# A change to a kernel

A Trainium2 kernel in raw Bass. Each change is traced through the code before it is run; then its result is given, and at the end why.

## The inputs

From the reference program:

~~~python
kernel_name = 'mk_adj_preln_d1_adj_r2_7d6f76'
_drawn_inputs = setup_inputs
def setup_inputs(seed: int=0):
    np.random.seed(seed)
    _w = jnp.asarray
    def _rec_inputs():
        import jax
        import jax.numpy as jnp
        _gk = jax.random.key(seed)
        x = -0.0005963 + 1.001 * jax.random.normal(jax.random.fold_in(_gk, 1), (64, 128, 384), jnp.float32)
        _a = jax.random.bernoulli(jax.random.fold_in(_gk, 2), 0.03125, (64, 128, 128))
        adj = _a
        return (x, adj)
    x, adj = _rec_inputs()
    def _L0_gnn_setup():
        import jax, jax.numpy as jnp
        import numpy as np
        ATT_HEAD = 12
        IN_DIM = 384
        OUT_DIM = IN_DIM // ATT_HEAD
        LEAKY_ALPHA = 0.2
        B, N = (8, 256)
        key = jax.random.key(seed)
        ks = jax.random.split(key, 8)
        feat_in = jax.random.normal(ks[0], (B, N, IN_DIM), dtype=jnp.float32)
        adj = jax.random.randint(ks[1], (B, N, N), 0, 2) > 0
        lim_W = float(np.sqrt(6.0 / (IN_DIM + OUT_DIM)))
        W = jax.random.uniform(ks[2], (ATT_HEAD, IN_DIM, OUT_DIM), minval=-lim_W, maxval=lim_W, dtype=jnp.float32)
        b = jnp.zeros((OUT_DIM,), dtype=jnp.float32)
        lim_w = float(np.sqrt(6.0 / (OUT_DIM + 1)))
        w_src = jax.random.uniform(ks[3], (ATT_HEAD, OUT_DIM, 1), minval=-lim_w, maxval=lim_w, dtype=jnp.float32)
        w_dst = jax.random.uniform(ks[4], (ATT_HEAD, OUT_DIM, 1), minval=-lim_w, maxval=lim_w, dtype=jnp.float32)
        std_H = float(np.sqrt(2.0 / (IN_DIM + IN_DIM)))
        H_w = jax.random.normal(ks[5], (IN_DIM, IN_DIM), dtype=jnp.float32) * std_H
        H_b = jax.random.normal(ks[6], (IN_DIM,), dtype=jnp.float32) * 0.01
        return {'feat_in': feat_in, 'adj': adj, 'W': W, 'b': b, 'w_src': w_src, 'w_dst': w_dst, 'H_w': H_w, 'H_b': H_b}
    _L0_gnn_all = _L0_gnn_setup()
    _L0_gnn_in = {k: v for k, v in _L0_gnn_all.items() if k in ('W', 'b', 'w_src', 'w_dst', 'H_w', 'H_b')}
    del _L0_gnn_all
    return {'x': x, 'adj': adj, 'L0_gnn_W': _L0_gnn_in['W'], 'L0_gnn_b': _L0_gnn_in['b'], 'L0_gnn_w_src': _L0_gnn_in['w_src'], 'L0_gnn_w_dst': _L0_gnn_in['w_dst'], 'L0_gnn_H_w': _L0_gnn_in['H_w'], 'L0_gnn_H_b': _L0_gnn_in['H_b']}
def setup_inputs(seed=0):
    import zlib
    import numpy as np
    out = dict(_drawn_inputs(seed))
    spreads = {'L0_gnn_b': (0.0, 0.1)}
    factors = {'L0_gnn_w_src': 3.24, 'L0_gnn_H_b': 34.149}
    for name, (base, spread) in spreads.items():
        noise = np.random.default_rng([zlib.crc32(name.encode()), seed]).standard_normal(out[name].shape)
        drawn = base * np.exp(spread * noise) if base else spread * noise
        out[name] = jnp.asarray(drawn.astype(out[name].dtype))
    for name, factor in factors.items():
        out[name] = (out[name] * factor).astype(out[name].dtype)
    return out
~~~

## The kernel

This version passes the check below. Parts that the changes do not touch are left out, as marked.

~~~python
from contextlib import ExitStack
import concourse.bass as bass
from concourse import mybir
F32 = mybir.dt.float32
BF16 = mybir.dt.bfloat16
F16 = mybir.dt.float16
ALU = mybir.AluOpType
ACT = mybir.ActivationFunctionType
AX = mybir.AxisListType
P = 128
NB = 64
D = 384
H = 12
E = D // H
KC = D // P
DG = 4
# ... lines 17 to 23 stand in the diff
UNITS = H // UG
SLOTS = 9
NK = 4 * H
EXW = NK + 1
W_, Q_, R_, U_ = (slice(i * H, (i + 1) * H) for i in range(4))
WS = 64.0
CAP = 1e13
DEG = -200.0
def build(nc, x, adjT, W, b, w_src, w_dst, HwT, H_b, out):
    with ExitStack() as ctx:
        def sb(name, shape, dt=F32):
            return ctx.enter_context(nc.sbuf_tensor(name, shape, dt))
        def bank(name):
            return ctx.enter_context(nc.psum_tensor(name, [P, 512], F32))
        def sem(name):
            return ctx.enter_context(nc.semaphore(name))
        W_sb = sb("W_sb", [P, 2, KC, D])
        W_hi = sb("W_hi", [P, 2, KC, D], F16)
        W_lo = sb("W_lo", [P, 2, KC, D], F16)
        ident = sb("ident", [P, P])
        ident_bf = sb("ident_bf", [P, P], BF16)
        ones_bf = sb("ones_bf", [P, P], BF16)
        deg_bf = sb("deg_bf", [P, 1], BF16)
        head_rows = sb("head_rows", [P, UG])
        minus_half = sb("minus_half", [P, 1])
        minus_one = sb("minus_one", [P, 1])
        dst_cols = sb("dst_cols", [P, KC * H])
        src_cols = sb("src_cols", [P, KC * H])
        proj = sb("proj", [P, KC, NK])
        BW = NK + 2 * D
        bias_row = sb("bias_row", [1, BW])
        bias_rest = sb("bias_rest", [1, BW])
        bias_part = sb("bias_part", [1, 3, BW], BF16)
        bias_tab = sb("bias_tab", [P, BW], BF16)
        warm = sb("warm", [P, 1])
        dst_row = sb("dst_row", [1, D])
        b_row = sb("b_row", [1, E])
        D_row = sb("D_row", [1, H])
        x_in = sb("x_in", [P, RING, D])
        adj_in = sb("adj_in", [P, RING, P], adjT.dtype)
        adj_bf = sb("adj_bf", [P, RING, P], BF16)
        adj_m = sb("adj_m", [P, RING, P])
        bn6 = sb("bn6", [P, 2, 6])
        mv = sb("mv", [P, RING, 2])
        veps = sb("veps", [P, RING, 1])
        rstd = sb("rstd", [P, RING, 1])
        nbias = sb("nbias", [P, RING, 1])
        h = sb("h", [P, RING, D])
        xh = sb("xh", [P, RING, D])
        hT_hi = sb("hT_hi", [P, 2, D], F16)
        hT_lo = sb("hT_lo", [P, 2, D], F16)
        th = sb("th", [P, 2, D])
        thT = sb("thT", [P, 2, D])
        gate = sb("gate", [P, RING, D])
        ex = sb("ex", [P, RING, EXW])
        uhv = sb("uhv", [P, RING, H * (E + 1)])
        Ew = sb("Ew", [P, UNITS, UG * P])
        rden = sb("rden", [P, H])
        f1 = sb("f1", [P, 2, D])
        ef = sb("ef", [P, 2, D])
        o_sb = sb("o_sb", [P, RING, D])
        rest = sb("rest", [P, 3, GB * H])
        parts = sb("parts", [P, 3, 3, GB * H], BF16)
        ind12 = sb("ind12", [P, GB * H], BF16)
        vtab = sb("vtab", [P, GB * P], BF16)
        rtab = sb("rtab", [P, GB * P], BF16)
        vT = sb("vT", [P, 2, UG, GB * P], BF16)
        rT = sb("rT", [P, 2, GB * P], BF16)
        ps_T = bank("ps_T")
        ps_hv = [bank("ps_hv0"), bank("ps_hv1")]
        ps_g = bank("ps_g")
        ps_m = bank("ps_m")
        ps_X = [bank("ps_X0"), bank("ps_X1")]
        ps_o = bank("ps_o")
        deg_ps = ps_m[:, P:P + GB * P]
        tab_ps = deg_ps.bitcast(BF16)
        pool_passed = sem("pool_passed")
        dve_passed = sem("dve_passed")
        sp_passed = sem("sp_passed")
        x_here = [sem("x_here0"), sem("x_here1")]
# ... lines 104 to 114 left out
        bn_done = sem("bn_done")
        stats_done = sem("stats_done")
        pool_step = sem("pool_step")
        norm_ready = sem("norm_ready")
        h_ready = sem("h_ready")
        xh_ready = sem("xh_ready")
        hT_made = sem("hT_made")
        hi_ready = sem("hi_ready")
        lo_ready = sem("lo_ready")
        w_hi_ready = sem("w_hi_ready")
        w_lo_ready = sem("w_lo_ready")
        hv_made = sem("hv_made")
        th_ready = sem("th_ready")
        gate_made = sem("gate_made")
        gate_ready = sem("gate_ready")
        thT_made = sem("thT_made")
        thT_ready = sem("thT_ready")
        sd_made = sem("sd_made")
        ex_ready = sem("ex_ready")
        hvb_made = sem("hvb_made")
        uhv_ready = sem("uhv_ready")
        ucol_ready = sem("ucol_ready")
        adj_cast = sem("adj_cast")
        deg_made = sem("deg_made")
        adj_ready = sem("adj_ready")
        r_capped = sem("r_capped")
        r_ready = sem("r_ready")
        tab_step = sem("tab_step")
        tab_ready = sem("tab_ready")
        tabT_made = sem("tabT_made")
        tabT_ready = sem("tabT_ready")
        X_made = sem("X_made")
        E_ready = sem("E_ready")
        o_made = sem("o_made")
        den_ready = sem("den_ready")
        f_ready = sem("f_ready")
        ef_ready = sem("ef_ready")
        mix_step = sem("mix_step")
# ... lines 153 to 158 stand in the diff
            eng.sem_inc(passed, 1)
# ... lines 160 to 174 stand in the diff
        NQ = NB // DG
        block = ctx.enter_context(nc.Block())
        @block.sync
        def _(sp):
            def load(q, par, n):
                need(sp, xh_ready, n - RING)
                if not isinstance(q, int):
                    settle(sp, sp_passed)
                need(sp, adj_cast, (q - 1) * (DG // GB))
                if not isinstance(q, int):
                    settle(sp, sp_passed)
                g = slice(par * DG, par * DG + DG)
                sp.dma_start(x_in[:, g, :], x_v[q]).then_inc(x_here[par], 16)
                sp.dma_start(adj_in[:, g, :], a_v[q]).then_inc(adj_here[par], 16)
            def store(q, par, n):
                sp.wait_ge(o_ready, n)
                settle(sp, sp_passed)
                g = slice(par * DG, par * DG + DG)
                sp.dma_start(o_v[q], o_sb[:, g, :]).then_inc(stored[par], 16)
            load(0, 0, DG)
            for t in range(KC):
                sp.dma_start(W_sb[:, 0, t, :], W[t * P:(t + 1) * P, :]).then_inc(weights_here, 16)
                sp.dma_start(W_sb[:, 1, t, :], HwT[t * P:(t + 1) * P, :]).then_inc(weights_here, 16)
            load(1, 1, 2 * DG)
            sp.wait_ge(bias_parts, 1)
            for p in range(3):
                sp.dma_start(bias_tab[p:p + 1, :], bias_part[:, p, :]).then_inc(biases_here, 16)
            load(2, 0, 3 * DG)
            load(3, 1, 4 * DG)
            with sp.Fori(0, NQ // 2 - 2) as it:
                for par in range(2):
                    store(it * 2 + par, par, (it * 2 + par + 1) * DG)
                    load(it * 2 + par + 4, par, (it * 2 + par + 5) * DG)
            for q in range(NQ - 4, NQ):
                store(q, q % 2, (q + 1) * DG)
            for par in range(2):
                sp.wait_ge(stored[par], 16 * (NQ // 2))
        @block.gpsimd
        def _(pool):
            pool.memset(minus_half[:, :], -0.5).then_inc(const_step, 1)
            pool.memset(ident[:, :], 0.0).then_inc(const_step, 1)
            pool.wait_ge(const_step, 2)
            pool.affine_select(out=ident[:, :], in_=ident[:, :], compare_op=ALU.not_equal, fill=1.0, base=0,
                               pattern=[[-1, P]], channel_multiplier=1).then_inc(idents, 1)
            pool.wait_ge(idents, 1)
# ... lines 220 to 227 stand in the diff
                    need(pool, o_made, (n - RING) * UNITS)
                    settle(pool, pool_passed)
                    pool.tensor_scalar(uhv[:, rl, E:H * (E + 1):E + 1], ex[:, rl, U_], WS, 0.0, ALU.mult,
# ... lines 231 to 247 stand in the diff
                    g = slice(par * GB, par * GB + GB)
                    pool.wait_ge(adj_here[(k + 1) // DG % 2], (it + (k + 1) // RING + 1) * 16)
                    need(pool, adj_ready, q + 1 - GR)
# ... lines 251 to 260 stand in the diff
                def kinds(t):
                    return t.rearrange("p k (b a) -> p k b a", b=GB)
                steps = [q * 4]
                def step(ins):
                    ins.then_inc(tab_step, 1)
                    steps[0] = steps[0] + 1
                    pool.wait_ge(tab_step, steps[0])
                    settle(pool, pool_passed)
                pool.wait_ge(r_ready, q + 1)
                need(pool, tabT_made, q)
                settle(pool, pool_passed)
                for kd in range(3):
                    last = pool.tensor_copy(kinds(parts[:, 0])[:, kd], exg[:, kd])
                step(last)
                for kd in range(3):
                    last = pool.tensor_tensor(kinds(rest)[:, kd], exg[:, kd], kinds(parts[:, 0])[:, kd],
                                              ALU.subtract)
                step(last)
                step(pool.tensor_copy(parts[:, 1], rest[:, :, :]))
                pool.tensor_copy(ind12[:, :].rearrange("p (b a) -> p b a", b=GB),
                                 ex[:, g, NK:NK + 1].broadcast_to((P, GB, H)))
                step(pool.tensor_tensor(parts[:, 2], rest[:, :, :], parts[:, 1], ALU.subtract))
                def table(t):
                    return t[:, :].rearrange("p (c s) -> p c s", s=32)[:, :, 0:UG * SLOTS]\
                        .rearrange("p c (m s) -> p c m s", m=UG)
                def one(p, kd, count):
                    return parts[:, p, kd, :].rearrange("p (c m o) -> p c m o", m=UG, o=1)\
                        .broadcast_to((P, GB * UNITS, UG, count))
                def many(kd, count):
                    return parts[:, 0:count, kd, :].rearrange("p s (c m) -> p c m s", m=UG)
                V, R = table(vtab), table(rtab)
                W, Q, Rr = range(3)
                pool.tensor_copy(V[:, :, :, 0:3], one(0, W, 3))
                pool.tensor_copy(V[:, :, :, 3:5], one(1, W, 2))
                pool.tensor_copy(V[:, :, :, 5:6], one(2, W, 1))
                pool.tensor_copy(V[:, :, :, 6:9], many(Q, 3))
                pool.tensor_copy(R[:, :, :, 0:3], many(Rr, 3))
                pool.tensor_copy(R[:, :, :, 3:5], many(Rr, 2))
                pool.tensor_copy(R[:, :, :, 5:6], one(0, Rr, 1))
                pool.tensor_copy(R[:, :, :, 6:9], ind12[:, :].rearrange("p (c m o) -> p c m o", m=UG, o=1)
                                 .broadcast_to((P, GB * UNITS, UG, 3))).then_inc(tab_ready, 1)
            every_slot(pool, slot)
        @block.scalar
# ... lines 304 to 351 stand in the diff
            act.wait_ge(zeroed, 2)
            for m in range(4):
                for cols, w in ((dst_cols, w_dst), (src_cols, w_src)):
                    act.dma_start(cols[E * m:E * m + E, m:m + 33:16],
                                  w.rearrange("(c m) e o -> m e (c o)", m=4)[m],
                                  allow_slow_non_contiguous=True).then_inc(proj_here, 16)
            act.wait_ge(const_step, 2)
            act.activation(warm[:, :], minus_half[:, :], ACT.Exp)
            def halve():
                act.wait_ge(weights_here, 32 * KC)
                for w in range(2):
                    for c in range(KC):
                        act.mul(W_hi[:, w, c, :], W_sb[:, w, c, :], WS).then_inc(w_hi_ready, 1)
                act.wait_ge(consts, 3)
            every_slot(act, slot, {0: halve})
        @block.vector
        def _(dve):
            dve.memset(dst_cols[:, :], 0.0).then_inc(zeroed, 1)
            dve.memset(src_cols[:, :], 0.0).then_inc(zeroed, 1)
            dve.memset(bias_tab[:, :], 0.0)
            dve.memset(ones_bf[:, :], 1.0)
            dve.memset(minus_one[:, :], -1.0)
            dve.memset(vtab[:, :], 0.0)
            dve.memset(rtab[:, :], 0.0)
            dve.memset(deg_bf[:, :], DEG).then_inc(consts, 1)
            def setup():
                dve.wait_ge(idents, 2)
                iv = ident[:, :].rearrange("p (g s) -> p g s", s=32)
                for m in range(UG):
                    last = dve.tensor_reduce(head_rows[:, m:m + 1], iv[:, :, SLOTS * m:SLOTS * m + SLOTS],
                                             AX.XY, ALU.add)
                last.then_inc(consts, 1)
                dve.wait_ge(rows_here, 48)
                dve.tensor_scalar(bias_row[:, NK:NK + D], bias_row[:, NK:NK + D], WS, None, ALU.mult)
                dve.tensor_reduce(D_row[:, :], dst_row[:, :].rearrange("p (a e) -> p a e", e=E), AX.X, ALU.add,
                                  apply_absolute_value=True).then_inc(bias_parts_step, 1)
                dve.tensor_scalar(bias_row[:, NK + D:BW].rearrange("p (a e) -> p a e", e=E),
                                  b_row[:, :].rearrange("p (o e) -> p o e", o=1).broadcast_to((1, H, E)),
                                  1.0, WS, ALU.add, ALU.mult)
                dve.wait_ge(bias_parts_step, 1)
                for cols, scale in ((W_, 1.0 - LEAKY), (Q_, 1.0), (R_, LEAKY - 1.0), (U_, -1.0)):
                    last = dve.tensor_scalar(bias_row[:, cols], D_row[:, :], scale, None, ALU.mult)
                last.then_inc(bias_parts_step, 1)
                dve.wait_ge(bias_parts_step, 2)
                dve.tensor_copy(bias_part[:, 0, :], bias_row[:, :]).then_inc(bias_parts_step, 1)
                dve.wait_ge(bias_parts_step, 3)
                dve.tensor_tensor(bias_rest[:, :], bias_row[:, :], bias_part[:, 0, :], ALU.subtract)\
                    .then_inc(bias_parts_step, 1)
                dve.wait_ge(bias_parts_step, 4)
                dve.tensor_copy(bias_part[:, 1, :], bias_rest[:, :]).then_inc(bias_parts_step, 1)
                dve.wait_ge(bias_parts_step, 5)
                dve.tensor_tensor(bias_part[:, 2, :], bias_rest[:, :], bias_part[:, 1, :], ALU.subtract)\
                    .then_inc(bias_parts, 1)
                dve.wait_ge(proj_here, 128)
                dv = dst_cols[:, :].rearrange("p (c a) -> p c a", a=H)
                sv = src_cols[:, :].rearrange("p (c a) -> p c a", a=H)
                for cols, w, scale in ((W_, dv, LEAKY - 1.0), (Q_, dv, -1.0), (R_, sv, LEAKY - 1.0), (U_, dv, 1.0)):
                    last = dve.tensor_scalar(proj[:, :, cols], w, scale, None, ALU.mult)
                last.then_inc(consts, 1)
            def setup_weights():
                for w in range(2):
                    for c in range(KC):
                        dve.wait_ge(w_hi_ready, KC * w + c + 1)
                        dve.scalar_tensor_tensor(out=W_lo[:, w, c, :], in0=W_sb[:, w, c, :], scalar=WS,
# ... lines 416 to 423 stand in the diff
                    out=Ew[:, u, :].rearrange("p (a i) -> p a i", a=UG),
                    in0=ps_X[u % 2][:, 0:UG * P].rearrange("p (a i) -> p a i", a=UG), scalar=1.0,
                    in1=adj_m[:, rm:rm + 1, :].broadcast_to((P, UG, P)), op0=ALU.max, op1=ALU.mult)\
# ... lines 427 to 466 stand in the diff
                    dve.wait_ge(ex_ready, n)
                    need(dve, o_made, (n - RING) * UNITS)
                    dve.tensor_tensor(
                        uhv[:, rl, :].rearrange("p (a e) -> p a e", a=H)[:, :, 0:E],
                        ps_hv[(k - 1) % 2][:, 0:D].rearrange("p (a e) -> p a e", a=H),
                        ex[:, rl, U_].rearrange("p (a o) -> p a o", o=1).broadcast_to((P, H, E)),
                        ALU.mult).then_inc(uhv_ready, 1)
                if live(c):
# ... lines 475 to 522 stand in the diff
                    last = pe.matmul(ps_X[u % 2][:, a * P:(a + 1) * P], vT[32 * u:32 * u + 32, par, a, cols],
# ... lines 524 to 541 stand in the diff
                hv, g = ps_hv[p0][:, 0:D], ps_g[:, 0:D]
                if live(n):
                    pe.wait_ge(hi_ready, n + 1)
                    need(pe, uhv_ready, n - 1)
# ... lines 546 to 596 stand in the diff
                    need(pe, adj_ready, q + 1)
                    for t, tab in enumerate((vtab, rtab)):
                        for b4 in range(GB):
                            last = pe.transpose(tab_ps[:, (t * GB + b4) * P:(t * GB + b4 + 1) * P],
                                                tab[:, b4 * P:(b4 + 1) * P], ident_bf[:, :])
                    last.then_inc(tabT_made, 1)
                if k % GB == 1 and live(n):
                    par = k // GB % GR
                    pe.wait_ge(adj_cast, it * GR + k // GB + 1)
# ... lines 606 to 632 stand in the diff
                pe.wait_ge(w_lo_ready, 2 * KC)
            pe.wait_ge(idents, 2)
            every_slot(pe, slot, {0: weights})
def kernel(x, adj, L0_gnn_W, L0_gnn_b, L0_gnn_w_src, L0_gnn_w_dst, L0_gnn_H_w, L0_gnn_H_b):
    import numpy as np
    import concourse.bacc as bacc
    from concourse.bass_utils import run_bass_kernel_spmd
    arrays = {
        "x": np.ascontiguousarray(x),
        "adjT": np.ascontiguousarray(np.transpose(adj, (0, 2, 1))),
        "W": np.ascontiguousarray(np.transpose(L0_gnn_W, (1, 0, 2))).reshape(D, D),
        "b": np.ascontiguousarray(L0_gnn_b),
        "w_src": np.ascontiguousarray(L0_gnn_w_src),
        "w_dst": np.ascontiguousarray(L0_gnn_w_dst),
        "HwT": np.ascontiguousarray(np.transpose(L0_gnn_H_w)),
        "H_b": np.ascontiguousarray(L0_gnn_H_b),
    }
    nc = bacc.Bacc("TRN2", target_bir_lowering=False, num_devices=1)
    args = [nc.dram_tensor(name, a.shape, mybir.dt.from_np(a.dtype), kind="ExternalInput").ap()
# ... lines 652 to 656 left out
~~~

## The check

Each version is built for the chip and then run in the instruction-level simulator with its race detector on. The run must end, and the outputs must be finite and agree with the reference within bounds. A version can fail by a data race, a semaphore race, a deadlock, NaN or inf, wrong values, a read of memory that it has not written, or a refusal by the build. The simulator fills memory that was never written with NaN and refuses most reads of bytes that still belong to an earlier tile.

## Change 1, to the kernel above

~~~diff
--- before.py
+++ after.py
@@ -17,7 +17,9 @@
 GB = 2
 RING = 8
 GR = RING // GB
-LAG = 3
+LAG = 4
+AHEAD = 3
+FIRST = LAG + 1
 EPS = 1e-5
 LEAKY = 0.2
 UG = 3
@@ -153,6 +155,8 @@
         o_ready = sem("o_ready")
         stored = [sem("stored0"), sem("stored1")]
         def need(eng, s, value):
+            if not isinstance(value, int):
+                assert value.min_val > 0
             if not isinstance(value, int) or value > 0:
                 eng.wait_ge(s, value)
         def settle(eng, passed):
@@ -160,15 +164,16 @@
         def live(n):
             return not isinstance(n, int) or 0 <= n < NB
         def every_slot(eng, slot, ahead={}):
-            for k in range(-2, RING):
+            turns = (NB - AHEAD - FIRST) // RING
+            for k in range(-AHEAD, RING + FIRST):
                 if k in ahead:
                     ahead[k]()
                 slot(0, k)
-            with eng.Fori(1, NB // RING - 1) as it:
-                for k in range(RING):
+            with eng.Fori(1, turns) as it:
+                for k in range(FIRST, RING + FIRST):
                     slot(it, k)
-            for k in range(RING + LAG + 1):
-                slot(NB // RING - 1, k)
+            for k in range(FIRST, NB + LAG + 1 - turns * RING):
+                slot(turns, k)
         x_v = x.rearrange("(q b) p d -> q p b d", b=DG)
         a_v = adjT.rearrange("(q b) j i -> q j b i", b=DG)
         o_v = out.rearrange("(q b) p d -> q p b d", b=DG)
@@ -220,8 +225,8 @@
             pool.tensor_copy(ident_bf[:, :], ident[:, :]).then_inc(idents, 1)
             def slot(it, k):
                 n = it * RING + k
-                n1, n2 = n + 1, n + 2
-                r1, r2 = (k + 1) % RING, (k + 2) % RING
+                n1, n2, n3 = n + 1, n + 2, n + 3
+                r2, r3 = (k + 2) % RING, (k + 3) % RING
                 if live(n - 1):
                     rl = (k - 1) % RING
                     pool.wait_ge(ex_ready, n)
@@ -231,17 +236,17 @@
                                        ALU.add).then_inc(ucol_ready, 1)
                 if k % GB == 0 and live(n - GB):
                     tables(it * GR + k // GB - 1, (k // GB - 1) % GR)
-                if live(n2):
-                    pool.wait_ge(stats_done, n2 + 1)
-                    need(pool, h_ready, n2 + 1 - RING)
+                if live(n3):
+                    pool.wait_ge(stats_done, n3 + 1)
+                    need(pool, h_ready, n3 + 1 - RING)
                     settle(pool, pool_passed)
-                    pool.tensor_scalar(veps[:, r2, :], mv[:, r2, 1:2], EPS, None, ALU.add).then_inc(pool_step, 1)
-                    pool.wait_ge(pool_step, n2 * 2 + 1)
-                    pool.tensor_tensor(rstd[:, r2, :], veps[:, r2, :], minus_half[:, :], ALU.pow)\
+                    pool.tensor_scalar(veps[:, r3, :], mv[:, r3, 1:2], EPS, None, ALU.add).then_inc(pool_step, 1)
+                    pool.wait_ge(pool_step, n3 * 2 + 1)
+                    pool.tensor_tensor(rstd[:, r3, :], veps[:, r3, :], minus_half[:, :], ALU.pow)\
                         .then_inc(pool_step, 1)
-                    pool.wait_ge(pool_step, n2 * 2 + 2)
+                    pool.wait_ge(pool_step, n3 * 2 + 2)
                     settle(pool, pool_passed)
-                    pool.tensor_scalar(nbias[:, r2, :], mv[:, r2, 0:1], rstd[:, r2, :], -1.0, ALU.mult,
+                    pool.tensor_scalar(nbias[:, r3, :], mv[:, r3, 0:1], rstd[:, r3, :], -1.0, ALU.mult,
                                        ALU.mult).then_inc(norm_ready, 1)
                 if k % GB == GB - 1 and live(n1):
                     q, par = it * GR + (k + 1) // GB, (k + 1) // GB % GR
@@ -251,10 +256,10 @@
                     need(pool, sd_made, (q + 1 - GR) * GB)
                     settle(pool, pool_passed)
                     pool.tensor_copy(adj_bf[:, g, :], adj_in[:, g, :]).then_inc(adj_cast, 1)
-                if live(n1):
-                    pool.wait_ge(h_ready, n1 + 1)
-                    need(pool, o_ready, n1 + 1 - RING)
-                    pool.tensor_tensor(xh[:, r1, :], x_in[:, r1, :], h[:, r1, :], ALU.add).then_inc(xh_ready, 1)
+                if live(n2):
+                    pool.wait_ge(h_ready, n2 + 1)
+                    need(pool, o_ready, n2 + 1 - RING)
+                    pool.tensor_tensor(xh[:, r2, :], x_in[:, r2, :], h[:, r2, :], ALU.add).then_inc(xh_ready, 1)
             def tables(q, par):
                 g = slice(par * GB, par * GB + GB)
                 exg = ex[:, g, 0:3 * H].rearrange("p b (k a) -> p k b a", k=3)
@@ -304,48 +309,48 @@
         def _(act):
             def slot(it, k):
                 n = it * RING + k
-                n1, c = n + 1, n - LAG - 1
-                r0, r1 = k % RING, (k + 1) % RING
-                if live(c):
-                    p = (k - LAG - 1) % 2
-                    act.wait_ge(f_ready, c + 1)
-                    act.activation(ef[:, p, :], f1[:, p, :], ACT.Exp, bias=minus_one[:, :]).then_inc(ef_ready, 1)
+                n1, n2, m = n + 1, n + 2, n - LAG
+                r0, r2 = k % RING, (k + 2) % RING
                 if live(n):
                     act.wait_ge(hv_made, n + 1)
                     need(act, thT_made, n - 1)
                     act.activation(th[:, k % 2, :], ps_hv[k % 2][:, 0:D], ACT.Tanh, scale=1.0 / WS)\
                         .then_inc(th_ready, 1)
                 if live(n1):
-                    act.wait_ge(norm_ready, n1 + 1)
-                    need(act, mix_step, (n1 - RING) * 3 + 2)
-                    need(act, xh_ready, n1 + 1 - RING)
-                    need(act, hT_made, n1 + 1 - RING)
-                    act.activation(h[:, r1, :], x_in[:, r1, :], ACT.Relu, bias=nbias[:, r1, :],
-                                   scale=rstd[:, r1, :]).then_inc(h_ready, 1)
+                    act.wait_ge(hT_made, n1 + 1)
+                    need(act, gate_made, n1 - 1)
+                    act.copy(hT_hi[:, (k + 1) % 2, :], ps_T[:, 0:D]).then_inc(hi_ready, 1)
+                if live(n2):
+                    act.wait_ge(norm_ready, n2 + 1)
+                    need(act, mix_step, (n2 - RING) * 3 + 2)
+                    need(act, xh_ready, n2 + 1 - RING)
+                    need(act, hT_made, n2 + 1 - RING)
+                    act.activation(h[:, r2, :], x_in[:, r2, :], ACT.Relu, bias=nbias[:, r2, :],
+                                   scale=rstd[:, r2, :]).then_inc(h_ready, 1)
+                if k % GB == 1 and live(n - 1 - GB):
+                    q, par = it * GR + k // GB - 1, (k // GB - 1) % 2
+                    act.wait_ge(tabT_made, q + 1)
+                    need(act, X_made, (q - 1) * GB * UNITS)
+                    for a in range(UG):
+                        act.mul(vT[:, par, a, :], tab_ps[:, 0:GB * P], head_rows[:, a:a + 1])
+                    act.copy(rT[:, par, :], tab_ps[:, GB * P:2 * GB * P]).then_inc(tabT_ready, 1)
                 if live(n):
                     act.wait_ge(thT_made, n + 1)
                     need(act, sd_made, n - 1)
                     act.copy(thT[:, k % 2, :], ps_T[:, 0:D]).then_inc(thT_ready, 1)
+                if live(m):
+                    p = (k - LAG) % 2
+                    act.wait_ge(f_ready, m + 1)
+                    act.activation(ef[:, p, :], f1[:, p, :], ACT.Exp, bias=minus_one[:, :]).then_inc(ef_ready, 1)
+                if live(n):
                     act.wait_ge(gate_made, n + 1)
                     need(act, mix_step, (n - RING) * 3 + 3)
                     act.activation(gate[:, r0, :], ps_g[:, 0:D], ACT.Tanh, scale=0.5 / WS).then_inc(gate_ready, 1)
-                if live(n1):
-                    act.wait_ge(hT_made, n1 + 1)
-                    need(act, gate_made, n1 - 1)
-                    act.copy(hT_hi[:, (k + 1) % 2, :], ps_T[:, 0:D]).then_inc(hi_ready, 1)
-                if live(n):
                     act.wait_ge(sd_made, n + 1)
                     need(act, tab_ready, it * GR + k // GB - GR + 1)
                     need(act, ucol_ready, n + 1 - RING)
                     need(act, uhv_ready, n + 1 - RING)
                     act.activation(ex[:, r0, :], ps_m[:, 0:EXW], ACT.Exp).then_inc(ex_ready, 1)
-                if k % GB == 0 and live(n - GB):
-                    q, par = it * GR + k // GB - 1, (k // GB - 1) % 2
-                    act.wait_ge(tabT_made, q + 1)
-                    need(act, X_made, (q - 1) * GB * UNITS)
-                    for m in range(UG):
-                        act.mul(vT[:, par, m, :], tab_ps[:, 0:GB * P], head_rows[:, m:m + 1])
-                    act.copy(rT[:, par, :], tab_ps[:, GB * P:2 * GB * P]).then_inc(tabT_ready, 1)
             act.dma_start(dst_row[:, :], w_dst.rearrange("a e o -> o (a e)")).then_inc(rows_here, 16)
             act.dma_start(b_row[:, :], b.rearrange("(o e) -> o e", o=1)).then_inc(rows_here, 16)
             act.dma_start(bias_row[:, NK:NK + D], H_b.rearrange("(o e) -> o e", o=1)).then_inc(rows_here, 16)
@@ -416,8 +421,8 @@
                                                  in1=W_hi[:, w, c, :], op0=ALU.mult, op1=ALU.subtract)\
                             .then_inc(w_lo_ready, 1)
             def weigh(it, k, u):
-                m = it * RING + k - LAG
-                rm = (k - LAG) % RING
+                m = it * RING + k
+                rm = k % RING
                 dve.wait_ge(X_made, m * UNITS + u + 1)
                 need(dve, o_made, (m - 1) * UNITS + u + 1)
                 dve.scalar_tensor_tensor(
@@ -427,40 +432,17 @@
                     .then_inc(E_ready, 1)
             def slot(it, k):
                 n = it * RING + k
-                n1, n2, m, c = n + 1, n + 2, n - LAG, n - LAG - 1
-                r2, rc, pc = (k + 2) % RING, (k - LAG - 1) % RING, (k - LAG - 1) % 2
-                ov = ps_o[:, 0:H * (E + 1)].rearrange("p (a e) -> p a e", a=H)
-                if live(c):
-                    dve.wait_ge(o_made, (c + 1) * UNITS)
-                    need(dve, f_ready, c)
-                    dve.reciprocal(rden[:, :].rearrange("p (a o) -> p a o", o=1), ov[:, :, E:E + 1])\
-                        .then_inc(den_ready, 1)
-                if live(c):
-                    dve.wait_ge(den_ready, c + 1)
-                    need(dve, o_ready, c - 1)
-                    dve.tensor_tensor(
-                        f1[:, pc, :].rearrange("p (a e) -> p a e", a=H), ov[:, :, 0:E],
-                        rden[:, :].rearrange("p (a o) -> p a o", o=1).broadcast_to((P, H, E)),
-                        ALU.mult).then_inc(f_ready, 1)
+                n1, n3, m, c = n + 1, n + 3, n - LAG, n - LAG - 1
+                r3, rc, pc, pm = (k + 3) % RING, (k - LAG - 1) % RING, (k - LAG - 1) % 2, (k - LAG) % 2
                 if k % GB == 0 and live(n - 1):
                     q, par = it * GR + k // GB - 1, (k // GB - 1) % GR
-                    g = slice(par * GB, par * GB + GB)
-                    dve.wait_ge(deg_made, q + 1)
-                    need(dve, E_ready, (q + 1 - GR) * GB * UNITS)
-                    dve.scalar_tensor_tensor(out=adj_m[:, g, :],
-                                             in0=deg_ps.rearrange("p (b i) -> p b i", b=GB),
-                                             scalar=0.0, in1=adj_bf[:, g, :], op0=ALU.is_equal, op1=ALU.add)\
-                        .then_inc(adj_ready, 1)
-                if live(n2):
-                    par = (k + 2) // DG % 2
-                    dve.wait_ge(x_here[par], (it + (k + 2) // RING + 1) * 16)
-                    need(dve, stats_done, n2 - 1)
-                    dve.bn_stats(bn6[:, k % 2, :], x_in[:, r2, :]).then_inc(bn_done, 1)
-                if live(m):
-                    if (k - LAG) % GB == 0:
-                        dve.wait_ge(adj_ready, it * GR + (k - LAG) // GB + 1)
-                    weigh(it, k, 0)
-                    weigh(it, k, 1)
+                    r = ex[:, par * GB:par * GB + GB, R_]
+                    ind = ex[:, par * GB:par * GB + GB, NK:NK + 1].broadcast_to((P, GB, H))
+                    dve.wait_ge(ex_ready, n)
+                    dve.tensor_scalar(r, r, CAP, None, ALU.min).then_inc(r_capped, 1)
+                    dve.wait_ge(r_capped, q + 1)
+                    dve.scalar_tensor_tensor(out=r, in0=ind, scalar=0.0, in1=r, op0=ALU.is_equal,
+                                             op1=ALU.mult).then_inc(r_ready, 1)
                 if live(n - 1):
                     rl = (k - 1) % RING
                     dve.wait_ge(hvb_made, n)
@@ -475,48 +457,69 @@
                     dve.wait_ge(ef_ready, c + 1)
                     dve.scalar_tensor_tensor(out=f1[:, pc, :], in0=ef[:, pc, :], scalar=1.0, in1=f1[:, pc, :],
                                              op0=ALU.min, op1=ALU.max).then_inc(mix_step, 1)
-                if live(n2):
-                    dve.wait_ge(bn_done, n2 + 1)
-                    need(dve, norm_ready, n2 + 1 - RING)
-                    settle(dve, dve_passed)
-                    dve.bn_aggr(mv[:, r2, :], bn6[:, k % 2, :]).then_inc(stats_done, 1)
+                if live(m):
+                    weigh(it, k - LAG, 2)
+                    weigh(it, k - LAG, 3)
+                if live(n3):
+                    par = (k + 3) // DG % 2
+                    dve.wait_ge(x_here[par], (it + (k + 3) // RING + 1) * 16)
+                    need(dve, stats_done, n3 - 1)
+                    dve.bn_stats(bn6[:, k % 2, :], x_in[:, r3, :]).then_inc(bn_done, 1)
                 if live(c):
                     dve.wait_ge(mix_step, c * 3 + 1)
                     dve.scalar_tensor_tensor(out=f1[:, pc, :], in0=h[:, rc, :], scalar=1.0, in1=f1[:, pc, :],
                                              op0=ALU.add, op1=ALU.subtract).then_inc(mix_step, 1)
-                if live(m):
-                    weigh(it, k, 2)
-                if live(m):
-                    weigh(it, k, 3)
+                if live(n3):
+                    dve.wait_ge(bn_done, n3 + 1)
+                    need(dve, norm_ready, n3 + 1 - RING)
+                    settle(dve, dve_passed)
+                    dve.bn_aggr(mv[:, r3, :], bn6[:, k % 2, :]).then_inc(stats_done, 1)
+                if live(n1):
+                    p1 = (k + 1) % 2
+                    dve.wait_ge(hi_ready, n1 + 1)
+                    dve.tensor_tensor(hT_lo[:, p1, :], ps_T[:, 0:D], hT_hi[:, p1, :], ALU.subtract)\
+                        .then_inc(lo_ready, 1)
                 if live(c):
                     dve.wait_ge(mix_step, c * 3 + 2)
                     dve.scalar_tensor_tensor(out=f1[:, pc, :], in0=gate[:, rc, :], scalar=1.0, in1=f1[:, pc, :],
                                              op0=ALU.add, op1=ALU.mult).then_inc(mix_step, 1)
+                if k % GB == 0 and live(n - 1):
+                    q, par = it * GR + k // GB - 1, (k // GB - 1) % GR
+                    g = slice(par * GB, par * GB + GB)
+                    dve.wait_ge(deg_made, q + 1)
+                    need(dve, E_ready, (q + 1 - GR) * GB * UNITS)
+                    dve.scalar_tensor_tensor(out=adj_m[:, g, :],
+                                             in0=deg_ps.rearrange("p (b i) -> p b i", b=GB),
+                                             scalar=0.0, in1=adj_bf[:, g, :], op0=ALU.is_equal, op1=ALU.add)\
+                        .then_inc(adj_ready, 1)
                 if live(c):
                     dve.wait_ge(mix_step, c * 3 + 3)
                     need(dve, stored[(k - LAG - 1) // DG % 2], (it + (k - LAG - 1) // RING) * 16)
                     dve.scalar_tensor_tensor(out=o_sb[:, rc, :], in0=f1[:, pc, :], scalar=-0.5,
                                              in1=xh[:, rc, :], op0=ALU.mult, op1=ALU.add).then_inc(o_ready, 1)
-                if k % GB == GB - 1 and live(n):
-                    q, par = it * GR + k // GB, k // GB % GR
-                    r = ex[:, par * GB:par * GB + GB, R_]
-                    ind = ex[:, par * GB:par * GB + GB, NK:NK + 1].broadcast_to((P, GB, H))
-                    dve.wait_ge(ex_ready, n + 1)
-                    dve.tensor_scalar(r, r, CAP, None, ALU.min).then_inc(r_capped, 1)
-                    dve.wait_ge(r_capped, q + 1)
-                    dve.scalar_tensor_tensor(out=r, in0=ind, scalar=0.0, in1=r, op0=ALU.is_equal,
-                                             op1=ALU.mult).then_inc(r_ready, 1)
-                if live(n1):
-                    p1 = (k + 1) % 2
-                    dve.wait_ge(hi_ready, n1 + 1)
-                    dve.tensor_tensor(hT_lo[:, p1, :], ps_T[:, 0:D], hT_hi[:, p1, :], ALU.subtract)\
-                        .then_inc(lo_ready, 1)
+                if live(m):
+                    ov = ps_o[:, 0:H * (E + 1)].rearrange("p (a e) -> p a e", a=H)
+                    dve.wait_ge(o_made, (m + 1) * UNITS)
+                    need(dve, f_ready, m)
+                    dve.reciprocal(rden[:, :].rearrange("p (a o) -> p a o", o=1), ov[:, :, E:E + 1])\
+                        .then_inc(den_ready, 1)
+                    dve.wait_ge(den_ready, m + 1)
+                    need(dve, o_ready, m - 1)
+                    dve.tensor_tensor(
+                        f1[:, pm, :].rearrange("p (a e) -> p a e", a=H), ov[:, :, 0:E],
+                        rden[:, :].rearrange("p (a o) -> p a o", o=1).broadcast_to((P, H, E)),
+                        ALU.mult).then_inc(f_ready, 1)
+                if live(m + 1):
+                    if (k - LAG + 1) % GB == 0:
+                        dve.wait_ge(adj_ready, it * GR + (k - LAG + 1) // GB + 1)
+                    weigh(it, k - LAG + 1, 0)
+                    weigh(it, k - LAG + 1, 1)
             every_slot(dve, slot, {-1: setup, 0: setup_weights})
         @block.tensor
         def _(pe):
             def outer(it, k, u):
-                m = it * RING + k - LAG
-                par, b4 = (k - LAG) // GB % 2, (k - LAG) % GB
+                m = it * RING + k
+                par, b4 = k // GB % 2, k % GB
                 cols = slice(b4 * P, b4 * P + P)
                 need(pe, E_ready, m * UNITS + u - 1)
                 for a in range(UG):
@@ -524,18 +527,22 @@
                                      rT[32 * u:32 * u + 32, par, cols], start=True, stop=True)
                 last.then_inc(X_made, 1)
             def attend(it, k, a):
-                m = it * RING + k - LAG
-                rm, u, pos = (k - LAG) % RING, a // UG, a % UG
+                m = it * RING + k
+                u, pos = a // UG, a % UG
                 cols = slice(a * (E + 1), (a + 1) * (E + 1))
+                if a == 0:
+                    pe.wait_ge(uhv_ready, m + 1)
+                    pe.wait_ge(ucol_ready, m + 1)
+                    need(pe, f_ready, m)
                 if pos == 0:
                     pe.wait_ge(E_ready, m * UNITS + u + 1)
-                last = pe.matmul(ps_o[:, cols], Ew[:, u, pos * P:(pos + 1) * P], uhv[:, rm, cols],
+                last = pe.matmul(ps_o[:, cols], Ew[:, u, pos * P:(pos + 1) * P], uhv[:, k % RING, cols],
                                  start=True, stop=True)
                 if pos == UG - 1:
                     last.then_inc(o_made, 1)
             def slot(it, k):
                 n = it * RING + k
-                n1, m = n + 1, n - LAG
+                n1, m, km = n + 1, n - LAG, k - LAG
                 r0, r1, p0 = k % RING, (k + 1) % RING, k % 2
                 hi = [hT_hi[:, p0, c * P:(c + 1) * P] for c in range(KC)]
                 lo = [hT_lo[:, p0, c * P:(c + 1) * P] for c in range(KC)]
@@ -546,51 +553,68 @@
                     for c in range(KC):
                         pe.matmul(hv, hi[c], W_hi[:, 0, c, :], start=(c == 0), stop=False)
                         pe.matmul(hv, hi[c], W_lo[:, 0, c, :], start=False, stop=False)
+                    pe.wait_ge(lo_ready, n + 1)
                 if live(m):
-                    if (k - LAG) % GB == 0:
-                        pe.wait_ge(tabT_ready, it * GR + (k - LAG) // GB + 1)
-                    outer(it, k, 0)
-                    outer(it, k, 1)
-                if live(n):
-                    pe.wait_ge(lo_ready, n + 1)
-                    for c in range(KC):
+                    outer(it, km, 2)
+                    outer(it, km, 3)
+                for c in range(KC):
+                    if live(n):
                         last = pe.matmul(hv, lo[c], W_hi[:, 0, c, :], start=False, stop=(c == KC - 1))
-                    last.then_inc(hv_made, 1)
+                        if c == KC - 1:
+                            last.then_inc(hv_made, 1)
+                    if live(m):
+                        attend(it, km, c)
                 if live(n):
                     need(pe, gate_ready, n)
                     pe.matmul(g, ones_bf[:, :], bias_tab[:, NK:NK + D], start=True, stop=False)
-                if live(m):
-                    pe.wait_ge(uhv_ready, m + 1)
-                    pe.wait_ge(ucol_ready, m + 1)
-                    need(pe, f_ready, m)
+                if live(n1):
+                    pe.wait_ge(h_ready, n1 + 1)
+                    need(pe, thT_ready, n)
+                    for c in range(KC):
+                        last = pe.transpose(ps_T[:, c * P:(c + 1) * P], h[:, r1, c * P:(c + 1) * P], ident[:, :])
+                    last.then_inc(hT_made, 1)
                 for c in range(KC):
                     if live(n):
                         pe.matmul(g, hi[c], W_hi[:, 1, c, :], start=False, stop=False)
                     if live(m):
-                        attend(it, k, 2 * c)
+                        attend(it, km, UG + 2 * c)
                     if live(n):
                         pe.matmul(g, hi[c], W_lo[:, 1, c, :], start=False, stop=False)
                     if live(m):
-                        attend(it, k, 2 * c + 1)
-                if live(m):
-                    outer(it, k, 2)
-                    outer(it, k, 3)
+                        attend(it, km, UG + 2 * c + 1)
                 if live(n):
                     pe.wait_ge(th_ready, n + 1)
+                    if live(n1):
+                        pe.wait_ge(lo_ready, n1 + 1)
                 for c in range(KC):
                     if live(n):
                         last = pe.transpose(ps_T[:, c * P:(c + 1) * P], th[:, p0, c * P:(c + 1) * P], ident[:, :])
                         if c == KC - 1:
                             last.then_inc(thT_made, 1)
                     if live(m):
-                        attend(it, k, 2 * UG + c)
-                for c in range(KC):
-                    if live(n):
-                        last = pe.matmul(g, lo[c], W_hi[:, 1, c, :], start=False, stop=(c == KC - 1))
-                        if c == KC - 1:
-                            last.then_inc(gate_made, 1)
-                    if live(m):
-                        attend(it, k, 3 * UG + c)
+                        attend(it, km, 3 * UG + c)
+                if live(m + 1):
+                    if (km + 1) % GB == 0:
+                        pe.wait_ge(tabT_ready, it * GR + (km + 1) // GB + 1)
+                    outer(it, km + 1, 0)
+                    outer(it, km + 1, 1)
+                if live(n):
+                    pe.matmul(g, lo[0], W_hi[:, 1, 0, :], start=False, stop=False)
+                    pe.matmul(g, lo[1], W_hi[:, 1, 1, :], start=False, stop=False)
+                    pe.wait_ge(thT_ready, n + 1)
+                    need(pe, ex_ready, n)
+                    tc = [thT[:, p0, c * P:(c + 1) * P] for c in range(KC)]
+                    pe.matmul(ps_m[:, 0:NK], tc[0], proj[:, 0, :], start=True, stop=False)
+                    pe.matmul(g, lo[2], W_hi[:, 1, 2, :], start=False, stop=True).then_inc(gate_made, 1)
+                    pe.matmul(ps_m[:, 0:NK], tc[1], proj[:, 1, :], start=False, stop=False)
+                    pe.matmul(hv, ones_bf[:, :], bias_tab[:, NK + D:BW], start=False, stop=True,
+                              skip_group_check=True).then_inc(hvb_made, 1)
+                    pe.matmul(ps_m[:, 0:NK], tc[2], proj[:, 2, :], start=False, stop=False)
+                    pe.matmul(ps_m[:, 0:NK], ones_bf[:, :], bias_tab[:, 0:NK], start=False, stop=True)
+                    if k % GB == 0:
+                        pe.wait_ge(adj_cast, it * GR + k // GB + 1)
+                    pe.matmul(ps_m[:, NK:EXW], adj_bf[:, r0, :], deg_bf[:, :], start=True, stop=True)\
+                        .then_inc(sd_made, 1)
                 if k % GB == 0 and live(n - GB):
                     q = it * GR + k // GB - 1
                     pe.wait_ge(tab_ready, q + 1)
@@ -606,27 +630,6 @@
                     need(pe, tabT_ready, it * GR + k // GB)
                     pe.matmul(deg_ps, ones_bf[:, :], adj_bf[:, par * GB:par * GB + GB, :]
                               .rearrange("p b i -> p (b i)"), start=True, stop=True).then_inc(deg_made, 1)
-                if live(n):
-                    pe.wait_ge(thT_ready, n + 1)
-                    need(pe, ex_ready, n)
-                if live(n1):
-                    pe.wait_ge(h_ready, n1 + 1)
-                for c in range(KC):
-                    if live(n1):
-                        last = pe.transpose(ps_T[:, c * P:(c + 1) * P], h[:, r1, c * P:(c + 1) * P], ident[:, :])
-                        if c == KC - 1:
-                            last.then_inc(hT_made, 1)
-                    if live(n):
-                        pe.matmul(ps_m[:, 0:NK], thT[:, p0, c * P:(c + 1) * P], proj[:, c, :],
-                                  start=(c == 0), stop=False)
-                if live(n):
-                    pe.matmul(ps_m[:, 0:NK], ones_bf[:, :], bias_tab[:, 0:NK], start=False, stop=True)
-                    if k % GB == 0:
-                        pe.wait_ge(adj_cast, it * GR + k // GB + 1)
-                    pe.matmul(ps_m[:, NK:EXW], adj_bf[:, r0, :], deg_bf[:, :], start=True, stop=True)\
-                        .then_inc(sd_made, 1)
-                    pe.matmul(hv, ones_bf[:, :], bias_tab[:, NK + D:BW], start=False, stop=True,
-                              skip_group_check=True).then_inc(hvb_made, 1)
             def weights():
                 pe.wait_ge(consts, 3)
                 pe.wait_ge(biases_here, 48)
~~~

### Trace

1. Hunks in order.
- Constants: `LAG` 4, `AHEAD` 3, `FIRST` 5.
- `need` gains an assert on `min_val`; `every_slot` gets new trip ranges.
- Pool: the norm chain moves to n+3, and `xh` to n+2.
- ACT: new order `th`, `hT_hi`, `h`(n+2), tables (odd k), `thT`, `ef`(m), gate, `ex`.
- DVE: R cap moves to the next even slot; `adj_m` moves late; reciprocal and `f1` use m; units 0 and 1 of m+1 are weighed at the end.
- PE: `outer` and `attend` take km; the hT transposes come early; the `ps_m` projection and `sd_made` now precede the table transposes and the `deg_ps` matmul.

2. Trips. `turns` = (64-3-5)//8 = 7. The prologue runs n = -3..12, the loop it = 1..6 with k = 5..12 runs n = 13..60, and the tail `slot(7, k)` with k = 5..12 runs n = 61..68. The largest looped n3 is 63, and the last c is 68-5 = 63. Nothing is skipped or repeated.

3. Could the new assert fire? At it = 1, k = 5 the values are positive: `(n - RING) * UNITS` = 20, `n2 + 1 - RING` = 8, stored (1+0)*16 = 16, `tab_ready` 4+2-4+1 = 3. At k = 6 `(q + 1 - GR) * GB * UNITS` = 24. On SP at it = 0, `n - RING` = 20-8 = 12 and `adj_cast` = 6. All are above 0.

4. `ps_T`. In slot n PE writes hT(n+1) after `need(pe, thT_ready, n)` and the earlier `pe.wait_ge(lo_ready, n + 1)`. th(n) follows `pe.wait_ge(lo_ready, n1 + 1)`, and that increment itself follows `hi_ready`, so both readers of hT are done. At n = 0 the `thT_ready` wait drops out and nothing is there to protect. The bank is ordered.

5. `hT_hi` and `hT_lo` have two slots. hT_hi(n+1) overwrites n-1 after `need(act, gate_made, n1 - 1)`, that is n. `gate_made` sits on the `lo[2]` matmul, the last reader of either half; matmuls complete in program order. Closed for both.

6. Rings of 8. h(n+2) replaces h(n-6), whose mix is in DVE slot n-1: `need(act, mix_step, (n2 - RING) * 3 + 2)`. xh(n+2) waits `o_ready` n-5, also DVE slot n-1. x(16) is wanted at DVE slot 13; `load(4, ...)` follows `store(0, ...)`, which needs `o_ready` 4, reached in DVE slot 8. No slot is reused early.

7. Can the new order hang? A middle slot n:
- PE `outer(it, km, 2)` needs unit 0 of m, weighed at the end of DVE slot n-1.
- DVE units 2 and 3 then run; DVE `hT_lo`(n+1) needs ACT `hi_ready`, which needs PE hT(n+1), which needs h(n+1) from ACT slot n-1.
- PE finishes the attends; DVE takes `o_made` (m+1)*4, makes `f1`(m), and ACT `ef`(m) follows.
- DVE's last weigh needs PE `outer(it, km + 1, 0)`. In odd n = 2q+3 PE needs `tabT_ready` q+1, which ACT makes in that slot before `thT`, from transposes PE made in slot 2q+2.

Start-up also unwinds: DVE slot -3 gives stats(0), ACT slot -2 gives h(0), PE slot -1 gives hT(0). No cycle appears.

8. `ps_o`, `f1`, `rden`, `Ew`: attend 0 waits `need(pe, f_ready, m)`; reciprocal(m) waits all four units of m; `f1[:, pm, :]` waits `o_ready` m-1; weigh waits `o_made` of the previous image's unit. Attend indices 0..2, 3..8, 9..11 cover the 12 heads. These stay exclusive.

9. `ps_m` holds two regions in one 2 KiB bank: columns 0:49, read by ACT `ex`, and `deg_ps` / `tab_ps` at columns 128:384. Are ACT's table reads ordered against PE? ACT reads `tab_ps` in slot 2q+3 before `thT`(n); PE's first projection there waits `pe.wait_ge(thT_ready, n + 1)`. ACT is strict FIFO, so that pair is ordered.

10. What about `ex`(n) against the next PE write into the bank? In slot 1 PE issues the `ps_m[:, NK:EXW]` matmul with `sd_made`, which releases ACT's `act.activation(ex[:, r0, :], ps_m[:, 0:EXW], ACT.Exp)`. PE's next work, since k = 1 skips the table block, is `pe.matmul(deg_ps, ...)`. Its waits are `adj_cast` 1, already met for the adjacency matmul of slot 0, and `need(pe, tabT_ready, 0)`, which emits nothing. No `ex_ready` wait stands between them. ACT can therefore read columns 0:49 while PE writes 128:384 of the same bank, all quadrants.

11. Does a later trip close it? At odd n = 2q+3 the wait is `tabT_ready` q+1, which ACT raises before `thT`(n) and so before `ex`(n). It does not cover `ex`(n). In the old order deg came before that slot's `sd`, and the earlier table copy on ACT followed the earlier `ex`, so the bank was handed over; that property went with the move.

12. Two more pairs. In slot 2q+2 the table transposes follow `sd`(2q+2) and wait `tab_ready` q+1 and `adj_ready` q+1; these rest on `ex` of image 2q+1, not of 2q+2, so `ex`(2q+2) is loose against them. DVE's `adj_m` read of `deg_ps` comes after `hT_lo`, while PE's projection(2q+2) waits only `thT_ready` and `ex_ready` n; neither follows `adj_ready` (the old code had that wait ahead of `sd`).

13. Is a clash at disjoint columns a fault? The Trainium skill's PSUM page says a TensorE write and a ScalarE or VectorE access to one bank and quadrant at once collide, disjoint columns included, and that guarding goes by bank and quadrant, not by address. By bytes alone the regions are disjoint and values would stay right.

14. Weighing. Slots, trip counts, waits and byte reuse hold up, with no hang found. The fault is the unordered sharing of bank `ps_m`, met first in slot 1 (`ex` against the `deg_ps` matmul), where the PE write is almost back to back with the matmul that releases the ACT read. A PSUM bank conflict is the forecast; the remaining doubt is whether disjoint columns are judged by bank or by byte.

Verdict before the run: it fails with a data race (chance of passing: 32 in 100).

### Result

The version failed with a data race.

~~~text
PsumBankConflict: PSUM bank conflict (core 0): Activation READ(ps_m) and the earlier PE WRITE(ps_m) both use PSUM bank 4, partitions 0-31, and nothing orders them: the earlier instruction is PE instruction #66 and engine Activation is only synchronized with PE instructions through #65.
Prior Instruction I-3239 :  PE Matmult wait:S[adj_cast]>=1 out=[dt.float32@ps_m_set+128:[[512, 128], [1, 256]]] in=[dt.bfloat16@adj_bf_set:[[1024, 128], [1, 256]], dt.bfloat16@ones_bf_set:[[128, 128], [1, 128]]] start_tensor_calc=True stop_tensor_calc=True tile_size=(128, 128) tile_position=(0, 0)  update:S[deg_made]++1
Current Instruction I-1155 : ACT Activation wait:S[sd_made]>=2 out=[dt.float32@ex_set+49:[[392, 128], [1, 49]]] in=[dt.float32@ps_m_set:[[512, 128], [1, 49]], 0, 1, 0] func=ActivationFunctionType.Exp  update:S[ex_ready]++1
~~~

## Trying a fix

Step 10 found it: the earlier PE write I-3239 is the first `deg_ps` matmul, PE #66; Activation read I-1155 is `ex`(1), released by `sd_made` 2 and synchronized with PE only through #65. Step 12's table transposes and `adj_m` read need the same handover of bank `ps_m`.

~~~diff
--- before.py
+++ after.py
@@ -604,4 +604,6 @@
                     pe.wait_ge(thT_ready, n + 1)
                     need(pe, ex_ready, n)
+                    if k % GB == 0:
+                        need(pe, adj_ready, it * GR + k // GB)
                     tc = [thT[:, p0, c * P:(c + 1) * P] for c in range(KC)]
                     pe.matmul(ps_m[:, 0:NK], tc[0], proj[:, 0, :], start=True, stop=False)
@@ -616,4 +618,5 @@
                     pe.matmul(ps_m[:, NK:EXW], adj_bf[:, r0, :], deg_bf[:, :], start=True, stop=True)\
                         .then_inc(sd_made, 1)
+                    pe.wait_ge(ex_ready, n + 1)
                 if k % GB == 0 and live(n - GB):
                     q = it * GR + k // GB - 1
~~~

PE now waits for `ex`(n) before either later write into `ps_m`, and for `adj_m`(q) before projection 2q+2. Table copies already precede `thT`. Both waits rest on PE work issued earlier, so no cycle appears; `ex_ready` ends at 64, and the wait is inside `live(n)`. At slot 0 the `adj_ready` wait drops out. A second hidden fault elsewhere is the main remaining risk. Chance of passing: 86 in 100.

The patched version passed the check.

The run confirms that both added waits pass the check together; neither was tried alone, and the patched version was not run on a chip. The patch cures the fault and keeps the moved projection. It makes `need(pe, ex_ready, n)` redundant after the first image and gives up PE running past `ex`(n) into other banks. The `deg_ps` matmul could instead go ahead of the odd slot's projection, behind `thT_ready` and `ex_ready`. That was not tried, and it orders only the reported pair: the table transposes and the `adj_m` read of step 12 would still need a wait or a move of their own.

## Why change 1 failed

The deciding rule is the Trainium skill's PSUM page: order goes by bank and quadrant, not by address. Before the change, slot 1 issued its `deg_ps` matmul ahead of its `sd_made` increment, so `ex`(1) followed it, and `pe.wait_ge(th_ready, n + 1)` covered `ex`(0). That page says colliding reads mostly return wrong data with an error status, so on a chip `ex`(1) can come out wrong when the two overlap; that was not run.

The trace in hindsight. Step 10 decided it, naming the pair, the slot and the missing `ex_ready` wait. The trip counts (-3..12, 13..60, 61..68) and the wait values 20, 8, 16, 3, 24, 12 and 6 recount correctly.

The result settles the doubt in steps 13 and 14: disjoint columns of one bank are reported. Both further pairs in step 12 recount as unordered, though the message names neither. The patched version orders both: `pe.wait_ge(ex_ready, n + 1)` stands ahead of the transposes, and `need(pe, adj_ready, it * GR + k // GB)` ahead of the even projection. No deciding step rested on left-out lines.

To carry over. When matmuls that share one PSUM bank at disjoint columns are reordered, list each ACT or DVE access to any column of that bank in the same quadrants. Find the wait that orders it against the next PE write there and against the other engine's accesses, first trips included, where `need` emits nothing.
